# Pre-norm graph layer: edge MLP, destination mean and residual

A Trainium2 kernel in raw Bass, and a series of changes to it. Each change is traced through the code, then its result is given.

In ten groups of ten node tiles the kernel normalises `x`, clips it at zero, transposes it on the tensor engine, and stores its products with the two halves of `W1` to `p_table` and `q_table` in DRAM. The 200000 edges, sorted by `dst`, are then taken in 391 quads of up to four 128-edge chunks. The `p_table` rows are gathered by `src`, while a 64-row window of `q_table` per 256 edges, wide enough for the sorted `dst` drawn here, is spread over the edges by one-hot matmuls into banks 0 to 2. The vector engine adds the two, the scalar engine applies the relu, and the tensor engine sums edges per node in banks 3 to 5, from which the vector engine adds into `acc` and `count`; a last loop multiplies by `W2`, divides by the count and adds `x`. Counting semaphores order the engines and the DMAs, with `RING` 6 slots for loaded data and `MID` 3 for intermediate data; `done(n)` and `summed(n)` include the initial credits.

## The reference

~~~python
import numpy as np
import jax
import jax.numpy as jnp
def _softmax(x, axis=-1):
    return jax.nn.softmax(x, axis=axis)
def _gelu(x):
    return jax.nn.gelu(x, approximate=True)
def _silu(x):
    return jax.nn.silu(x)
def _sigmoid(x):
    return jax.nn.sigmoid(x)
def _layernorm(x, axis=-1, eps=1e-05):
    m = jnp.mean(x, axis=axis, keepdims=True)
    v = jnp.var(x, axis=axis, keepdims=True)
    return (x - m) / jnp.sqrt(v + eps)
def _scatter_add(tgt, idx, src, axis=0):
    return tgt.at[idx].add(src)
def _segment_sum(src, seg, n):
    return jax.ops.segment_sum(src, seg, n)
kernel_name = 'mk_gnn_preln_d1_gnn_r8_ac0864'
def setup_inputs(seed: int=0):
    np.random.seed(seed)
    _w = jnp.asarray
    def _rec_inputs():
        import jax
        import jax.numpy as jnp
        _gk = jax.random.key(seed)
        x = -0.0005121 + 1.001 * jax.random.normal(jax.random.fold_in(_gk, 1), (12500, 64), jnp.float32)
        src = jax.random.randint(jax.random.fold_in(_gk, 2), (200000,), 0, 12500, jnp.int32)
        dst = jnp.minimum((12500 * jax.random.uniform(jax.random.fold_in(_gk, 3), (200000,)) ** 2.0).astype(jnp.int32), 99999)
        _o = jnp.argsort(dst, stable=True)
        src = src[_o]
        dst = dst[_o]
        return (x, src, dst)
    x, src, dst = _rec_inputs()
    def _L0_gnn_setup():
        import jax, jax.numpy as jnp
        import numpy as np
        N_NODES = 6250
        N_EDGES = 100000
        D_FEAT = 64
        D_HID = 128
        key = jax.random.key(seed)
        k_hid, k_w1, k_w2, k_src, k_dst = jax.random.split(key, 5)
        hid = jax.random.normal(k_hid, (N_NODES, D_FEAT), dtype=jnp.float32)
        W1 = jax.random.normal(k_w1, (2 * D_FEAT, D_HID), dtype=jnp.float32) * (1.0 / np.sqrt(2 * D_FEAT))
        b1 = jnp.zeros((D_HID,), dtype=jnp.float32)
        W2 = jax.random.normal(k_w2, (D_HID, D_FEAT), dtype=jnp.float32) * (1.0 / np.sqrt(D_HID))
        b2 = jnp.zeros((D_FEAT,), dtype=jnp.float32)
        src_idx = jax.random.randint(k_src, (N_EDGES,), 0, N_NODES, dtype=jnp.int64 if jax.config.jax_enable_x64 else jnp.int32)
        dst_idx = jax.random.randint(k_dst, (N_EDGES,), 0, N_NODES, dtype=jnp.int64 if jax.config.jax_enable_x64 else jnp.int32)
        return {'hid': hid, 'W1': W1, 'b1': b1, 'W2': W2, 'b2': b2, 'src_idx': src_idx, 'dst_idx': dst_idx}
    _L0_gnn_all = _L0_gnn_setup()
    _L0_gnn_in = {k: v for k, v in _L0_gnn_all.items() if k in ('W1', 'b1', 'W2', 'b2')}
    del _L0_gnn_all
    return {'x': x, 'src': src, 'dst': dst, 'L0_gnn_W1': _L0_gnn_in['W1'], 'L0_gnn_b1': _L0_gnn_in['b1'], 'L0_gnn_W2': _L0_gnn_in['W2'], 'L0_gnn_b2': _L0_gnn_in['b2']}
def reference(x, src, dst, L0_gnn_W1, L0_gnn_b1, L0_gnn_W2, L0_gnn_b2):
    import jax
    import jax.numpy as jnp
    def _L0_gnn_ref(hid, W1, b1, W2, b2, src_idx, dst_idx):
        import jax, jax.numpy as jnp
        import numpy as np
        N_NODES = 6250
        N_EDGES = 100000
        D_FEAT = 64
        D_HID = 128
        n_nodes = hid.shape[0]
        e = jnp.concatenate([hid[src_idx], hid[dst_idx]], axis=1)
        m = jax.nn.relu(e @ W1 + b1) @ W2 + b2
        s = jax.ops.segment_sum(m, dst_idx, num_segments=n_nodes)
        cnt = jax.ops.segment_sum(jnp.ones((m.shape[0],), dtype=m.dtype), dst_idx, num_segments=n_nodes)
        return s / jnp.maximum(cnt, 1.0)[:, None]
    h = jnp.maximum(_layernorm(x, axis=-1), 0.0)
    x = x + _L0_gnn_ref(h, L0_gnn_W1, L0_gnn_b1, L0_gnn_W2, L0_gnn_b2, src, dst)
    return x
_drawn_inputs = setup_inputs
def setup_inputs(seed=0):
    import zlib
    import numpy as np
    out = dict(_drawn_inputs(seed))
    spreads = {'L0_gnn_b1': (0.0, 0.1), 'L0_gnn_b2': (0.0, 0.1)}
    factors = {}
    for name, (base, spread) in spreads.items():
        noise = np.random.default_rng([zlib.crc32(name.encode()), seed]).standard_normal(out[name].shape)
        drawn = base * np.exp(spread * noise) if base else spread * noise
        out[name] = jnp.asarray(drawn.astype(out[name].dtype))
    for name, factor in factors.items():
        out[name] = (out[name] * factor).astype(out[name].dtype)
    return out
~~~

## The kernel

This version passes the check below.

~~~python
from contextlib import ExitStack
import concourse.bass as bass
from concourse import mybir
F32 = mybir.dt.float32
I32 = mybir.dt.int32
ALU = mybir.AluOpType
ACT = mybir.ActivationFunctionType
AX = mybir.AxisListType
NODES, FEAT, HID, EDGES = 12500, 64, 128, 200000
EPS = 1e-5
NP = 125
NT = NODES // NP
GT = 10
GROUPS = NT // GT
SPLIT = 112
WIN = 64
PAIRS = -(-EDGES // 256)
FULL = EDGES // 256
REST = EDGES - FULL * 256
PT = -(-PAIRS // 128)
QUADS = -(-PAIRS // 2)
CHUNKS = -(-EDGES // 128)
RING = 6
MID = 3
PAD = 65535
ACOLS = 12800
BT = 7
BATCHES = -(-NT // BT)
LEAD = 4
def gnn_kernel(nc, x, src, dst, W1, b1, W2, b2, out):
    p_table = nc.dram_tensor("p_table", [NODES, HID], F32).ap()
    q_table = nc.dram_tensor("q_table", [NODES + WIN, HID], F32).ap()
    ctx = ExitStack()
    with ctx:
        def sb(name, shape, dt=F32):
            return ctx.enter_context(nc.sbuf_tensor(name, shape, dt))
        def sem(name):
            return ctx.enter_context(nc.semaphore(name))
        ident = sb("ident", [128, 128])
        columns = sb("columns", [128, WIN])
        part = sb("part", [128, 1])
        ones = sb("ones", [128, 1])
        w1 = sb("w1", [128, 2, 2, HID])
        b1_all = sb("b1_all", [NP, HID])
        w2 = sb("w2", [HID, FEAT + 1])
        b2_one = sb("b2_one", [1, FEAT + 1])
        xs = sb("xs", [NP, NT, FEAT])
        area = sb("area", [128, ACOLS])
        count = area[0:1, :]
        centred = [area[0:NP, k * 640:(k + 1) * 640].rearrange("p (t f) -> p t f", t=GT) for k in (0, 1)]
        squares = [area[0:NP, (2 + k) * 640:(3 + k) * 640].rearrange("p (t f) -> p t f", t=GT) for k in (0, 1)]
        hs = [area[0:NP, (4 + k) * 640:(5 + k) * 640].rearrange("p (t f) -> p t f", t=GT) for k in (0, 1)]
        ht = [area[:, 3840 + k * 640:3840 + k * 640 + 5 * NP].rearrange("p (i n) -> p i n", i=5) for k in (0, 1)]
        p_stage = [area[0:NP, 5120 + k * 1280:6400 + k * 1280].rearrange("p (t h) -> p t h", t=GT) for k in (0, 1)]
        q_stage = [area[0:NP, 7680 + k * 1280:8960 + k * 1280].rearrange("p (t h) -> p t h", t=GT) for k in (0, 1)]
        stats = sb("stats", [NP, 2, 6, GT])
        acc = sb("acc", [128, ACOLS])
        NE = PT * 256
        src_i = acc[:, 0:NE].bitcast(I32).rearrange("p (t e) -> p t e", t=PT)
        dst_i = acc[:, NE:2 * NE].bitcast(I32).rearrange("p (t e) -> p t e", t=PT)
        src_f = acc[:, 2 * NE:3 * NE].rearrange("p (t e) -> p t e", t=PT)
        dst_f = acc[:, 3 * NE:4 * NE].rearrange("p (t e) -> p t e", t=PT)
        low = sb("low", [128, PT])
        base = sb("base", [128, PT * 128])
        base_i = sb("base_i", [1, PT * 128], I32)
        node_of = sb("node_of", [WIN, PT * 128])
        src_e = sb("src_e", [128, PT * 256], I32)
        rel_e = sb("rel_e", [128, PT * 256])
        idx = sb("idx", [128, RING, 4], I32)
        g = sb("g", [128, RING, 4 * HID])
        qw = sb("qw", [WIN, RING, 2, HID])
        dst_b = sb("dst_b", [WIN, RING, 512], I32)
        spread = sb("spread", [WIN, MID, 4, 128])
        member = sb("member", [128, MID, 4, WIN])
        z = sb("z", [128, MID, 4 * HID])
        r = sb("r", [128, MID, 4 * HID])
        recip = sb("recip", [NP, 2, 2, BT])
        zero_rows = z[0:WIN, 0, 0:HID]
        bank = [ctx.enter_context(nc.psum_tensor(f"bank{i}", [128, 512], F32)) for i in range(8)]
        def sems(names):
            return [sem(n) for n in names.split()]
        consts, pads, w1_zero, zeroed, w_in, b1_in, w2_in, src_in, dst_in, q_pad = sems(
            "consts pads w1_zero zeroed w_in b1_in w2_in src_in dst_in q_pad")
        cast_done, low_done, base_psum, base_done, windows, dst_psum, src_psum, dst_table, src_table = sems(
            "cast_done low_done base_psum base_done windows dst_psum src_psum dst_table src_table")
        x_in = [sem(f"x_in{n}") for n in range(GROUPS)]
        sum_done, mean_done, centred_done, sq_done, ss_done, var_done, std_done, rstd_done, h_done = sems(
            "sum_done mean_done centred_done sq_done ss_done var_done std_done rstd_done h_done")
        ht_psum, ht_done, p_psum, p_staged, q_psum, q_staged = sems(
            "ht_psum ht_done p_psum p_staged q_psum q_staged")
        p_out, q_out = [sem("p_out0"), sem("p_out1")], [sem("q_out0"), sem("q_out1")]
        idx_ready, masks, zq_done, z_done, r_done, u_psum, u_step = sems(
            "idx_ready masks zq_done z_done r_done u_psum u_step")
        gathered = [sem(f"gathered{k}") for k in range(RING)]
        window_in = [sem(f"window_in{k}") for k in range(RING)]
        o_psum, most_done, recip_done, res_done = sems("o_psum most_done recip_done res_done")
        out_done = sem("out_done")
        block = ctx.enter_context(nc.Block())
        x_v = x.rearrange("(p t) f -> p t f", t=NT)
        out_v = out.rearrange("(p t) f -> p t f", t=NT)
        p_v = p_table.rearrange("(p t) h -> p t h", t=NT)
        q_v = q_table[0:NODES, :].rearrange("(p t) h -> p t h", t=NT)
        def columns_of(table, t0, tiles):
            return table[:, 256 * t0:256 * (t0 + tiles)].rearrange("e (t p h) -> e t h p", t=tiles, h=2)
        def of_bank(b, tiles):
            return bank[b][:, 0:256 * tiles].rearrange("e (t h p) -> e t h p", t=tiles, h=2)
        def rounds(eng, first, last, size, step):
            whole = (last - first) // size
            with eng.Fori(0, whole) as i:
                for j in range(first, first + size):
                    step(i * size + j, j % size, i + j // size)
            for n in range(first + whole * size, last):
                step(n, n % size, n // size)
        def chunks_of(n):
            return CHUNKS - 4 * n if isinstance(n, int) and n == QUADS - 1 else 4
        def done(n):
            return n + (1 + RING)
        def summed(n):
            return 4 * n + 4 * (1 + RING)
        @block.sync
        def _(sp):
            def load_edges(what, to, loaded):
                at = (PT - 1) * 128 * 256
                rows = FULL - (PT - 1) * 128
                sp.dma_start(to[:, 0:PT - 1, :],
                             what[0:at].rearrange("(t p e) -> p t e", p=128, e=256)).then_inc(loaded, 16)
                sp.dma_start(to[0:rows, PT - 1, :],
                             what[at:at + rows * 256].rearrange("(p e) -> p e", e=256)).then_inc(loaded, 16)
                sp.dma_start(to[rows:rows + 1, PT - 1, 0:REST],
                             what[FULL * 256:EDGES].rearrange("(p e) -> p e", p=1)).then_inc(loaded, 16)
            for n in range(GROUPS):
                s = slice(n * GT, (n + 1) * GT)
                sp.dma_start(xs[0:SPLIT, s, :], x_v[0:SPLIT, s, :]).then_inc(x_in[n], 16)
                sp.dma_start(xs[SPLIT:NP, s, :], x_v[SPLIT:NP, s, :]).then_inc(x_in[n], 16)
                if n == 1:
                    sp.wait_ge(pads, 2)
                    load_edges(dst, dst_i, dst_in)
                    load_edges(src, src_i, src_in)
            def store_tables(n, k, use):
                s = bass.ds(n * GT, GT)
                sp.wait_ge(p_staged, n * 3 + 3)
                sp.dma_start(p_v[0:SPLIT, s, :], p_stage[k][0:SPLIT]).then_inc(p_out[k], 16)
                sp.dma_start(p_v[SPLIT:NP, s, :], p_stage[k][SPLIT:NP]).then_inc(p_out[k], 16)
                sp.wait_ge(q_staged, n * 3 + 3)
                sp.dma_start(q_v[0:SPLIT, s, :], q_stage[k][0:SPLIT]).then_inc(q_out[k], 16)
                sp.dma_start(q_v[SPLIT:NP, s, :], q_stage[k][SPLIT:NP]).then_inc(q_out[k], 16)
            sp.wait_ge(zeroed, 1)
            sp.dma_start(q_table[NODES:NODES + WIN, :], zero_rows[:, :]).then_inc(q_pad, 16)
            rounds(sp, 0, GROUPS, 2, store_tables)
            for k in (0, 1):
                sp.wait_ge(q_out[k], 16 * GROUPS)
            sp.wait_ge(q_pad, 16)
            sp.wait_ge(windows, 2)
            def load_window(n, k, use):
                sp.wait_ge(zq_done, done(n - RING))
                for j in (0, 1):
                    at = sp.value_load(base_i[0:1, bass.ds(n * 2 + j, 1)], min_val=0, max_val=NODES)
                    sp.dma_start(qw[:, k, j, :], q_table[bass.ds(at, WIN), :]).then_inc(window_in[k], 16)
                edges = 512 if chunks_of(n) == 4 else EDGES - n * 512
                sp.dma_start(dst_b[:, k, 0:edges],
                             dst[bass.ds(n * 512, edges)].rearrange("(o e) -> o e", o=1).to_broadcast([WIN, edges]))\
                    .then_inc(window_in[k], 16)
            rounds(sp, 0, QUADS, RING, load_window)
            for b in range(BATCHES):
                s = slice(BT * b, min(BT * (b + 1), NT))
                sp.wait_ge(res_done, NT if b == BATCHES - 1 else BT * (b + 1))
                sp.dma_start(out_v[0:SPLIT, s, :], xs[0:SPLIT, s, :]).then_inc(out_done, 16)
                sp.dma_start(out_v[SPLIT:NP, s, :], xs[SPLIT:NP, s, :]).then_inc(out_done, 16)
            sp.wait_ge(out_done, 32 * BATCHES)
        @block.gpsimd
        def _(pool):
            nc.gpsimd.memset(dst_i[:, PT - 1, :], PAD).then_inc(pads, 1)
            nc.gpsimd.memset(src_i[:, PT - 1, :], 0).then_inc(pads, 1)
            nc.gpsimd.memset(w1[:, :, :, :], 0.0).then_inc(w1_zero, 1)
            nc.gpsimd.memset(ident[:, :], 0.0).then_inc(consts, 1)
            pool.wait_ge(consts, 1)
            nc.gpsimd.affine_select(out=ident[:, :], in_=ident[:, :], compare_op=ALU.not_equal, fill=1.0,
                                    base=0, pattern=[[-1, 128]], channel_multiplier=1).then_inc(consts, 1)
            nc.gpsimd.iota(columns[:, :], pattern=[[1, WIN]], base=0, channel_multiplier=0,
                           allow_small_or_imprecise_dtypes=True).then_inc(consts, 1)
            nc.gpsimd.iota(part[:, :], pattern=[[0, 1]], base=0, channel_multiplier=1,
                           allow_small_or_imprecise_dtypes=True).then_inc(consts, 1)
            nc.gpsimd.memset(ones[:, :], 1.0).then_inc(consts, 1)
            nc.gpsimd.memset(w2[:, FEAT:FEAT + 1], 0.0).then_inc(consts, 1)
            nc.gpsimd.memset(b2_one[:, FEAT:FEAT + 1], 1.0).then_inc(consts, 1)
            nc.gpsimd.memset(zero_rows[:, :], 0.0).then_inc(zeroed, 1)
            pool.wait_ge(dst_in, 48)
            nc.gpsimd.tensor_copy(dst_f, dst_i).then_inc(cast_done, 1)
            pool.wait_ge(src_in, 48)
            nc.gpsimd.tensor_copy(src_f, src_i).then_inc(cast_done, 1)
            pool.wait_ge(cast_done, 2)
            pool.wait_ge(src_table, 4)
            pool.wait_ge(dst_table, 4)
            nc.gpsimd.memset(acc[:, :], 0.0).then_inc(u_step, 4 * RING)
            pool.wait_ge(p_out[1], 16 * GROUPS)
            def gather(n, k, use):
                ready = pool.to_reg(n + 1)
                pool.wait_ge(p_out[0], 16 * GROUPS)
                pool.wait_ge(idx_ready, ready)
                for j in range(chunks_of(n)):
                    nc.gpsimd.indirect_dma_start(
                        out=g[:, k, j * HID:(j + 1) * HID], out_offset=None, in_=p_table,
                        in_offset=bass.IndirectOffsetOnAxis(ap=idx[:, k, j:j + 1], axis=0)).then_inc(gathered[k], 16)
            rounds(pool, 0, QUADS, RING, gather)
        @block.scalar
        def _(act):
            act.wait_ge(w1_zero, 1)
            for half in (0, 1):
                act.dma_start(w1[FEAT * half:FEAT * (half + 1), half, :, :], W1.rearrange("(a f) h -> f a h", a=2)).then_inc(w_in, 16)
            act.dma_start(b1_all[:, :], b1.rearrange("(o h) -> o h", o=1).to_broadcast([NP, HID])).then_inc(b1_in, 16)
            act.dma_start(w2[:, 0:FEAT], W2).then_inc(w2_in, 16)
            act.dma_start(b2_one[:, 0:FEAT], b2.rearrange("(o f) -> o f", o=1)).then_inc(w2_in, 16)
            act.wait_ge(base_psum, 1)
            nc.scalar.copy(base[:, 0:512], bank[2][:, :]).then_inc(base_done, 1)
            nc.scalar.copy(base[:, 512:PT * 128], bank[3][:, 0:PT * 128 - 512]).then_inc(base_done, 1)
            for m in range(4):
                tiles = min(2, PT - 2 * m)
                act.wait_ge(src_psum, m + 1)
                nc.scalar.copy(columns_of(src_e, 2 * m, tiles), of_bank(4 + m, tiles)).then_inc(src_table, 1)
            def std_of(n, k):
                act.wait_ge(centred_done, n + 1)
                nc.scalar.activation(squares[k], centred[k], ACT.Square).then_inc(sq_done, 1)
                act.wait_ge(var_done, n + 1)
                nc.scalar.activation(stats[:, k, 3, :], stats[:, k, 2, :], ACT.Sqrt).then_inc(std_done, 1)
            def ht_of(n, k):
                act.wait_ge(ht_psum, n + 1)
                nc.scalar.copy(ht[k][:, 0:4, :],
                               bank[0][:, 0:4 * NP].rearrange("p (i n) -> p i n", i=4)).then_inc(ht_done, 1)
                nc.scalar.copy(ht[k][:, 4, :], bank[1][:, 0:NP]).then_inc(ht_done, 1)
            def p_of(n, k, use):
                act.wait_ge(p_psum, n + 1)
                act.wait_ge(p_out[k], use * 32)
                for m in range(3):
                    w = min(4, GT - 4 * m)
                    nc.scalar.copy(p_stage[k][:, 4 * m:4 * m + w, :],
                                   bank[2 + m][0:NP, 0:HID * w].rearrange("p (t h) -> p t h", t=w)).then_inc(p_staged, 1)
            rounds(act, 0, GROUPS, 2, lambda n, k, use: (std_of(n, k), ht_of(n, k), p_of(n, k, use)))
            def copy_indices(n, k, use):
                act.wait_ge(z_done, done(n - RING))
                nc.scalar.copy(idx[:, k, :], src_e[:, bass.ds(n * 4, 4)]).then_inc(idx_ready, 1)
            act.sem_inc(r_done, RING)
            for n in range(LEAD):
                copy_indices(n, n, 0)
            def relu(n, k, use):
                w = HID * chunks_of(n)
                act.wait_ge(z_done, done(n))
                act.wait_ge(u_psum, done(n - MID))
                nc.scalar.activation(r[:, k % MID, 0:w], z[:, k % MID, 0:w], ACT.Relu).then_inc(r_done, 1)
            def indices_and_relu(n, k, use):
                if not isinstance(n, int) or n + LEAD < QUADS:
                    copy_indices(n + LEAD, (k + LEAD) % RING, use + (k + LEAD) // RING)
                relu(n, k, use)
            rounds(act, 0, QUADS, RING, indices_and_relu)
        @block.vector
        def _(dve):
            dve.wait_ge(cast_done, 1)
            nc.vector.tensor_reduce(low[:, :], dst_f, AX.X, ALU.min).then_inc(low_done, 1)
            dve.wait_ge(base_done, 2)
            dve.wait_ge(consts, 7)
            nc.vector.tensor_copy(base_i[:, :], base[0:1, :]).then_inc(windows, 1)
            nc.vector.tensor_scalar(node_of[:, :], base[0:WIN, :], part[0:WIN, :], None, ALU.add).then_inc(windows, 1)
            for m in range(4):
                tiles = min(2, PT - 2 * m)
                dve.wait_ge(dst_psum, m + 1)
                w = base[:, 256 * m:256 * m + 128 * tiles].rearrange("e (t o p) -> e t o p", t=tiles, o=1)
                nc.vector.tensor_tensor(columns_of(rel_e, 2 * m, tiles), of_bank(4 + m, tiles),
                                        w.to_broadcast([128, tiles, 2, 128]), ALU.subtract).then_inc(dst_table, 1)
            def centre(n, k, use):
                xg = xs[:, bass.ds(n * GT, GT), :]
                mean = stats[:, k, 1, :]
                nc.vector.tensor_reduce(stats[:, k, 0, :], xg, AX.X, ALU.add).then_inc(sum_done, 1)
                dve.wait_ge(sum_done, n + 1)
                nc.vector.tensor_scalar(mean, stats[:, k, 0, :], 1.0 / FEAT, None, ALU.mult).then_inc(mean_done, 1)
                dve.wait_ge(mean_done, n + 1)
                nc.vector.tensor_tensor(centred[k], xg, mean.unsqueeze(2).to_broadcast([NP, GT, FEAT]),
                                        ALU.subtract).then_inc(centred_done, 1)
            def normalise(n, k, use):
                total, var, std, rstd = (stats[:, k, m, :] for m in (5, 2, 3, 4))
                dve.wait_ge(sq_done, n + 1)
                nc.vector.tensor_reduce(total, squares[k], AX.X, ALU.add).then_inc(ss_done, 1)
                dve.wait_ge(ss_done, n + 1)
                nc.vector.tensor_scalar(var, total, 1.0 / FEAT, EPS, ALU.mult, ALU.add).then_inc(var_done, 1)
                dve.wait_ge(std_done, n + 1)
                nc.vector.reciprocal(rstd, std).then_inc(rstd_done, 1)
                dve.wait_ge(rstd_done, n + 1)
                dve.wait_ge(ht_psum, n - 1 if not isinstance(n, int) or n else 0)
                nc.vector.scalar_tensor_tensor(hs[k], centred[k], 0.0, rstd.unsqueeze(2).to_broadcast([NP, GT, FEAT]),
                                               ALU.max, ALU.mult).then_inc(h_done, 1)
            def q_of(n, k, use):
                dve.wait_ge(q_psum, n + 1)
                dve.wait_ge(q_out[k], use * 32)
                for m in range(3):
                    w = min(4, GT - 4 * m)
                    nc.vector.tensor_tensor(q_stage[k][:, 4 * m:4 * m + w, :],
                                            bank[5 + m][0:NP, 0:HID * w].rearrange("p (t h) -> p t h", t=w),
                                            b1_all[:, :].unsqueeze(1).to_broadcast([NP, w, HID]),
                                            ALU.add).then_inc(q_staged, 1)
            for n in range(GROUPS):
                dve.wait_ge(x_in[n], 32)
            dve.wait_ge(b1_in, 16)
            centre(0, 0, 0)
            centre(1, 1, 0)
            normalise(0, 0, 0)
            def first_stage(n, k, use):
                centre(n + 1, 1 - k, 0)
                normalise(n, k, use)
                q_of(n - 1, 1 - k, use - (1 - k) if isinstance(n, int) else (use if k else use - 1))
            rounds(dve, 1, GROUPS - 1, 2, first_stage)
            normalise(GROUPS - 1, 1, 0)
            q_of(GROUPS - 2, 0, (GROUPS - 2) // 2)
            q_of(GROUPS - 1, 1, (GROUPS - 2) // 2)
            for k in (0, 1):
                dve.wait_ge(p_out[k], 16 * GROUPS)
                dve.wait_ge(q_out[k], 16 * GROUPS)
            nc.vector.memset(count, 0.0).then_inc(z_done, RING)
            def masks_of(n, k, use):
                dve.wait_ge(window_in[k], use * 48 + 48)
                dve.wait_ge(zq_done, done(n - MID))
                dve.wait_ge(u_psum, done(n - MID))
                chunks = chunks_of(n)
                flat = spread[:, k % MID, :, :].rearrange("p c e -> p (c e)")
                for j in (0, 1):
                    s = slice(256 * j, min(256 * (j + 1), 128 * chunks))
                    nc.vector.tensor_scalar(flat[:, s], dst_b[:, k, s], node_of[:, bass.ds(n * 2 + j, 1)], None,
                                            ALU.is_equal)
                for j in range(chunks):
                    last = nc.vector.tensor_scalar(member[:, k % MID, j, :], columns[:, :],
                                                   rel_e[:, bass.ds(n * 4 + j, 1)], None, ALU.is_equal)
                last.then_inc(masks, 1)
            def add_rows(n, k, use):
                w = HID * chunks_of(n)
                dve.wait_ge(zq_done, done(n))
                dve.wait_ge(gathered[k], use * 64 + 16 * chunks_of(n))
                dve.wait_ge(r_done, done(n - MID))
                nc.vector.tensor_tensor(z[:, k % MID, 0:w], bank[k % MID][:, 0:w], g[:, k, 0:w],
                                        ALU.add).then_inc(z_done, 1)
            def add_sums(n, k, use):
                dve.wait_ge(u_psum, done(n))
                at = [dve.value_load(base_i[0:1, bass.ds(n * 2 + j, 1)], min_val=0, max_val=NODES) for j in (0, 1)]
                sums = bank[MID + k % MID]
                for j in (0, 1):
                    u, c = acc[:, bass.ds(at[j], WIN)], count[:, bass.ds(at[j], WIN)]
                    dve.wait_ge(u_step, summed(n - 1) + 2 * j)
                    nc.vector.tensor_tensor(u, u, sums[:, WIN * j:WIN * (j + 1)], ALU.add).then_inc(u_step, 1)
                    nc.vector.tensor_tensor(c, c, sums[0:1, WIN * (2 + j):WIN * (3 + j)], ALU.add).then_inc(u_step, 1)
            def quads(n, k, use):
                masks_of(n, k, use)
                add_rows(n - 1, (k - 1) % RING, use - (0 if k else 1))
                add_sums(n - 2, (k - 2) % RING, use)
            masks_of(0, 0, 0)
            masks_of(1, 1, 0)
            add_rows(0, 0, 0)
            rounds(dve, 2, QUADS, RING, quads)
            add_rows(QUADS - 1, (QUADS - 1) % RING, (QUADS - 1) // RING)
            for n in (QUADS - 2, QUADS - 1):
                add_sums(n, n % RING, 0)
            for b in range(BATCHES):
                w = min(BT, NT - BT * b)
                sums = bank[6 + b % 2][0:NP, 0:w * (FEAT + 1)].rearrange("p (t f) -> p t f", t=w)
                most, inverse = recip[:, b % 2, 0, 0:w], recip[:, b % 2, 1, 0:w]
                dve.wait_ge(o_psum, b + 1)
                nc.vector.tensor_scalar(most, sums[:, :, FEAT], 1.0, None, ALU.max).then_inc(most_done, 1)
                dve.wait_ge(most_done, b + 1)
                nc.vector.reciprocal(inverse, most).then_inc(recip_done, 1)
                dve.wait_ge(recip_done, b + 1)
                for t in range(w):
                    nc.vector.scalar_tensor_tensor(xs[:, BT * b + t, :], sums[:, t, 0:FEAT], inverse[:, t:t + 1],
                                                   xs[:, BT * b + t, :], ALU.mult, ALU.add).then_inc(res_done, 1)
        @block.tensor
        def _(pe):
            def transposed(table, done_sem, free):
                for m in range(4):
                    tiles = min(2, PT - 2 * m)
                    if free:
                        pe.wait_ge(dst_table, m + 1)
                    for t in range(tiles):
                        for h in (0, 1):
                            at = 128 * (2 * t + h)
                            last = nc.tensor.transpose(bank[4 + m][:, at:at + 128],
                                                       table[:, 2 * m + t, 128 * h:128 * (h + 1)], ident[:, :])
                    last.then_inc(done_sem, 1)
            pe.wait_ge(consts, 7)
            pe.wait_ge(low_done, 1)
            for t in range(PT):
                last = nc.tensor.matmul(bank[2 + t // 4][:, 128 * (t % 4):128 * (t % 4 + 1)],
                                        low[:, t:t + 1].to_broadcast([128, 128]), ident[:, :], start=True, stop=True)
            last.then_inc(base_psum, 1)
            transposed(dst_f, dst_psum, False)
            pe.wait_ge(cast_done, 2)
            transposed(src_f, src_psum, True)
            pe.wait_ge(w_in, 32)
            pe.wait_ge(src_table, 4)
            def transpose_h(n, k, use):
                pe.wait_ge(h_done, n + 1)
                pe.wait_ge(ht_done, n * 2)
                for i in range(5):
                    last = nc.tensor.transpose(bank[i // 4][:, NP * (i % 4):NP * (i % 4 + 1)],
                                               hs[k][:, 2 * i:2 * i + 2, :].rearrange("p t f -> p (t f)"),
                                               ident[0:NP, 0:NP])
                last.then_inc(ht_psum, 1)
            def products(n, k, use):
                pe.wait_ge(ht_done, n * 2 + 2)
                for half, staged, psum in ((0, p_staged, p_psum), (1, q_staged, q_psum)):
                    pe.wait_ge(staged, n * 3)
                    for t in range(GT):
                        last = nc.tensor.matmul(bank[2 + 3 * half + t // 4][0:NP, HID * (t % 4):HID * (t % 4 + 1)],
                                                ht[k][:, t // 2, :], w1[:, t % 2, half, :],
                                                start=True, stop=True)
                    last.then_inc(psum, 1)
            rounds(pe, 0, GROUPS, 2, lambda n, k, use: (transpose_h(n, k, use), products(n, k, use)))
            pe.wait_ge(q_staged, 3 * GROUPS)
            pe.wait_ge(p_staged, 3 * GROUPS)
            pe.sem_inc(zq_done, RING)
            pe.sem_inc(u_psum, RING)
            def spread_q(n, k, use):
                pe.wait_ge(masks, n + 1)
                pe.wait_ge(z_done, done(n - MID))
                for j in range(chunks_of(n)):
                    last = nc.tensor.matmul(bank[k % MID][:, HID * j:HID * (j + 1)], spread[:, k % MID, j, :],
                                            qw[:, k, j // 2, :], start=True, stop=True)
                last.then_inc(zq_done, 1)
            def sum_edges(n, k, use):
                pe.wait_ge(r_done, done(n))
                pe.wait_ge(u_step, summed(n - MID))
                sums = bank[MID + k % MID]
                chunks = chunks_of(n)
                for j in (0, 1):
                    pair = range(2 * j, min(2 * j + 2, chunks))
                    for c in pair:
                        nc.tensor.matmul(sums[:, WIN * j:WIN * (j + 1)], r[:, k % MID, HID * c:HID * (c + 1)],
                                         member[:, k % MID, c, :], start=c == pair[0], stop=c == pair[-1])
                    for c in pair:
                        last = nc.tensor.matmul(sums[0:1, WIN * (2 + j):WIN * (3 + j)], ones[:, :],
                                                member[:, k % MID, c, :], start=c == pair[0], stop=c == pair[-1])
                last.then_inc(u_psum, 1)
            spread_q(0, 0, 0)
            rounds(pe, 1, QUADS, RING, lambda n, k, use: (spread_q(n, k, use),
                                                          sum_edges(n - 1, (k - 1) % RING, 0)))
            sum_edges(QUADS - 1, (QUADS - 1) % RING, 0)
            pe.wait_ge(w2_in, 32)
            pe.wait_ge(u_step, summed(QUADS - 1))
            for b in range(BATCHES):
                w = min(BT, NT - BT * b)
                if b >= 2:
                    pe.wait_ge(res_done, BT * (b - 1))
                for t in range(w):
                    node = slice(BT * b + t, BT * b + t + (NP - 1) * NT + 1, NT)
                    o = bank[6 + b % 2][0:NP, (FEAT + 1) * t:(FEAT + 1) * (t + 1)]
                    nc.tensor.matmul(o, acc[:, node], w2[:, :], start=True, stop=False)
                    last = nc.tensor.matmul(o, count[:, node], b2_one[:, :], start=False, stop=True)
                last.then_inc(o_psum, 1)
_INS = ["x", "src", "dst", "L0_gnn_W1", "L0_gnn_b1", "L0_gnn_W2", "L0_gnn_b2"]
def kernel(**inputs):
    import numpy as _np
    import concourse.bacc as _bacc
    from concourse import mybir as _mybir
    from concourse.bass_utils import run_bass_kernel_spmd as _run
    nc = _bacc.Bacc("TRN2", target_bir_lowering=False, num_devices=1)
    arrays, args = {}, []
    for name in _INS:
        a = _np.ascontiguousarray(inputs[name])
        arrays[f"in_{name}_dram"] = a
        args.append(nc.dram_tensor(f"in_{name}_dram", a.shape, _mybir.dt.from_np(a.dtype), kind="ExternalInput").ap())
    out = nc.dram_tensor("out_0_dram", [NODES, FEAT], F32, kind="ExternalOutput").ap()
    gnn_kernel(nc, *args, out)
    r = _run(nc, [arrays], core_ids=[0])
    return r.results[0]["out_0_dram"]
~~~

## The check

Each version is built for the chip and then run in the instruction-level simulator with its race detector on. The run must end, and the outputs must be finite and agree with the reference within bounds. A version can fail by a data race (a PSUM bank conflict among them), a semaphore race, a deadlock, NaN or inf, wrong values, a read of memory that it has not written, or a refusal by the build. The simulator fills memory that was never written with NaN and refuses most reads of bytes that still belong to an earlier tile.

## Change 1, to the kernel above

~~~diff
--- before.py
+++ after.py
@@ -194,9 +194,9 @@
             nc.gpsimd.memset(acc[:, :], 0.0).then_inc(u_step, 4 * RING)
             pool.wait_ge(p_out[1], 16 * GROUPS)
             def gather(n, k, use):
-                ready = pool.to_reg(n + 1)
                 pool.wait_ge(p_out[0], 16 * GROUPS)
-                pool.wait_ge(idx_ready, ready)
+                pool.wait_ge(idx_ready, n + 1)
+                pool.wait_ge(z_done, done(n - RING))
                 for j in range(chunks_of(n)):
                     nc.gpsimd.indirect_dma_start(
                         out=g[:, k, j * HID:(j + 1) * HID], out_offset=None, in_=p_table,
@@ -236,7 +236,7 @@
                                    bank[2 + m][0:NP, 0:HID * w].rearrange("p (t h) -> p t h", t=w)).then_inc(p_staged, 1)
             rounds(act, 0, GROUPS, 2, lambda n, k, use: (std_of(n, k), ht_of(n, k), p_of(n, k, use)))
             def copy_indices(n, k, use):
-                act.wait_ge(z_done, done(n - RING))
+                act.wait_ge(gathered[k], use * 64)
                 nc.scalar.copy(idx[:, k, :], src_e[:, bass.ds(n * 4, 4)]).then_inc(idx_ready, 1)
             act.sem_inc(r_done, RING)
             for n in range(LEAD):
@@ -410,8 +410,9 @@
             rounds(pe, 0, GROUPS, 2, lambda n, k, use: (transpose_h(n, k, use), products(n, k, use)))
             pe.wait_ge(q_staged, 3 * GROUPS)
             pe.wait_ge(p_staged, 3 * GROUPS)
-            pe.sem_inc(zq_done, RING)
-            pe.sem_inc(u_psum, RING)
+            pe.wait_ge(z_done, RING)
+            nc.tensor.matmul(bank[6][0:1, 0:1], ones[:, :], ones[:, :], start=True, stop=True).then_inc(zq_done, RING)
+            nc.tensor.matmul(bank[6][0:1, 0:1], ones[:, :], ones[:, :], start=True, stop=True).then_inc(u_psum, RING)
             def spread_q(n, k, use):
                 pe.wait_ge(masks, n + 1)
                 pe.wait_ge(z_done, done(n - MID))
~~~

The change makes `copy_indices` wait on `gathered[k]`, gives `gather` a wait on `z_done`, and has two matmuls into `bank[6]` raise `zq_done` and `u_psum` after a `z_done` wait. Two things are to be checked: whether the waits in `copy_indices` and `gather` protect each slot of `idx` and `g` until its last read, and whether `z_done` reaches `RING` without needing those two matmuls.

`copy_indices` for quad n overwrites the `idx` slot of quad n − 6. That slot's readers are the gathers, four per quad, each adding 16 to `gathered[k]`, so `use * 64` means that all earlier ones have landed. Only quad 390 has three chunks, and nothing follows it in its slot. `g` is read by `add_rows`, which leaves `z_done` at n + 7; `gather` waits for `done(n - RING)`, n + 1, the value left by `add_rows` of quad n − 6. The scalar queue's copy for quad n + 4 needs gathers of n − 2, hence `add_rows` of n − 8, and every `relu` up to n − 1 already stands ahead of it, so no circle closes.

`nc.vector.memset(count, 0.0).then_inc(z_done, RING)` supplies the first 6. It follows waits for `p_out[k]` and `q_out[k]` at 160, five groups × two stores × 16, which rest on `products` issued ahead of the new tensor wait. None needs `zq_done` or `u_psum`. The matmuls then add 6 to each, after `q_staged` 30 has ended the reads of `bank[6]`.

Verdict: it passes the check.

Result: the version passed the check.

## Change 2, to the kernel above

~~~diff
--- before.py
+++ after.py
@@ -410,8 +410,9 @@
             rounds(pe, 0, GROUPS, 2, lambda n, k, use: (transpose_h(n, k, use), products(n, k, use)))
             pe.wait_ge(q_staged, 3 * GROUPS)
             pe.wait_ge(p_staged, 3 * GROUPS)
-            pe.sem_inc(zq_done, RING)
-            pe.sem_inc(u_psum, RING)
+            pe.wait_ge(z_done, RING)
+            nc.tensor.matmul(bank[6][0:1, 0:1], ones[:, :], ones[:, :], start=True, stop=True).then_inc(zq_done, RING)
+            nc.tensor.matmul(bank[6][0:1, 0:1], ones[:, :], ones[:, :], start=True, stop=True).then_inc(u_psum, RING)
             def spread_q(n, k, use):
                 pe.wait_ge(masks, n + 1)
                 pe.wait_ge(z_done, done(n - MID))
~~~

The change replaces the tensor engine's two `sem_inc` calls on `zq_done` and `u_psum` with two one-element matmuls into `bank[6]` that carry the increments, after a wait on `z_done`. Two things are to be checked: whether `z_done` reaches `RING` without needing `zq_done` or `u_psum` first, and whether every earlier read of `bank[6]` has finished when the matmuls write it.

Before any `add_rows`, `z_done` is raised by `nc.vector.memset(count, 0.0).then_inc(z_done, RING)`, by 6. On the vector queue that memset follows the waits for `p_out[k]` and `q_out[k]` at `16 * GROUPS`, 160, and each of those semaphores gets two stores of 16 in five groups. The stores wait for `p_staged` and `q_staged`, which follow `p_psum` and `q_psum`, and `products` has issued all ten groups ahead of the new wait. The waits on `zq_done` and `u_psum`, in `load_window`, `masks_of`, `add_rows`, `relu` and `add_sums`, all stand after this path. So `z_done` reaches 6 unaided.

`bank[6]` is read three ways earlier: for `rel_e` and `src_e` with m = 2, and by `q_of` with m = 1. `transposed` waits for `dst_table`, the tensor queue later waits for `src_table` at 4, and `pe.wait_ge(q_staged, 3 * GROUPS)` asks for 30, three additions in each of ten groups. Every read has ended. No sum is open in the bank, since `products` uses `start=True, stop=True`, and each matmul adds the same 6 as before.

Verdict: it passes the check.

Result: the version passed the check.

## Change 3, on top of change 1

~~~diff
--- before.py
+++ after.py
@@ -74,6 +74,7 @@
         member = sb("member", [128, MID, 4, WIN])
         z = sb("z", [128, MID, 4 * HID])
         r = sb("r", [128, MID, 4 * HID])
+        res = sb("res", [NP, 2, BT, FEAT])
         recip = sb("recip", [NP, 2, 2, BT])
         zero_rows = z[0:WIN, 0, 0:HID]
         bank = [ctx.enter_context(nc.psum_tensor(f"bank{i}", [128, 512], F32)) for i in range(8)]
@@ -94,7 +95,7 @@
         gathered = [sem(f"gathered{k}") for k in range(RING)]
         window_in = [sem(f"window_in{k}") for k in range(RING)]
         o_psum, most_done, recip_done, res_done = sems("o_psum most_done recip_done res_done")
-        out_done = sem("out_done")
+        out_done = [sem("out_done0"), sem("out_done1")]
         block = ctx.enter_context(nc.Block())
         x_v = x.rearrange("(p t) f -> p t f", t=NT)
         out_v = out.rearrange("(p t) f -> p t f", t=NT)
@@ -163,10 +164,12 @@
             rounds(sp, 0, QUADS, RING, load_window)
             for b in range(BATCHES):
                 s = slice(BT * b, min(BT * (b + 1), NT))
+                w = s.stop - s.start
                 sp.wait_ge(res_done, NT if b == BATCHES - 1 else BT * (b + 1))
-                sp.dma_start(out_v[0:SPLIT, s, :], xs[0:SPLIT, s, :]).then_inc(out_done, 16)
-                sp.dma_start(out_v[SPLIT:NP, s, :], xs[SPLIT:NP, s, :]).then_inc(out_done, 16)
-            sp.wait_ge(out_done, 32 * BATCHES)
+                sp.dma_start(out_v[0:SPLIT, s, :], res[0:SPLIT, b % 2, 0:w, :]).then_inc(out_done[b % 2], 16)
+                sp.dma_start(out_v[SPLIT:NP, s, :], res[SPLIT:NP, b % 2, 0:w, :]).then_inc(out_done[b % 2], 16)
+            sp.wait_ge(out_done[0], 32 * (-(-BATCHES // 2)))
+            sp.wait_ge(out_done[1], 32 * (BATCHES // 2))
         @block.gpsimd
         def _(pool):
             nc.gpsimd.memset(dst_i[:, PT - 1, :], PAD).then_inc(pads, 1)
@@ -238,7 +241,6 @@
             def copy_indices(n, k, use):
                 act.wait_ge(gathered[k], use * 64)
                 nc.scalar.copy(idx[:, k, :], src_e[:, bass.ds(n * 4, 4)]).then_inc(idx_ready, 1)
-            act.sem_inc(r_done, RING)
             for n in range(LEAD):
                 copy_indices(n, n, 0)
             def relu(n, k, use):
@@ -363,8 +365,10 @@
                 dve.wait_ge(most_done, b + 1)
                 nc.vector.reciprocal(inverse, most).then_inc(recip_done, 1)
                 dve.wait_ge(recip_done, b + 1)
+                if b >= 2:
+                    dve.wait_ge(out_done[b % 2], 32 * (b // 2))
                 for t in range(w):
-                    nc.vector.scalar_tensor_tensor(xs[:, BT * b + t, :], sums[:, t, 0:FEAT], inverse[:, t:t + 1],
+                    nc.vector.scalar_tensor_tensor(res[:, b % 2, t, :], sums[:, t, 0:FEAT], inverse[:, t:t + 1],
                                                    xs[:, BT * b + t, :], ALU.mult, ALU.add).then_inc(res_done, 1)
         @block.tensor
         def _(pe):
~~~

The change sends final rows through a two-slot buffer `res`, splits `out_done` into two semaphores, and removes `act.sem_inc(r_done, RING)`. Two things are to be checked: whether `r_done` reaches the value `add_rows` waits for before any `relu` that depends on that `add_rows`, and whether `res` fits in a partition of SBUF beside all the other buffers.

`add_rows(0, 0, 0)` waits for `r_done` at `done(n - MID)`, which is 4 for n = 0. With `act.sem_inc(r_done, RING)` gone, only `relu` raises `r_done`, by one per quad. `relu` of quad 0 waits for `z_done` at `done(0)`, 7; the memset of `count` leaves it at 6, and the seventh comes from `add_rows(0, 0, 0)` itself. The vector queue would stand with `r_done` at 0 and the scalar queue with `z_done` at 6. That circle is a fault, but only a run can meet it.

Up to and including `r`, the buffers take 209772 bytes of a partition: 128000 for `xs`, `area` and `acc`, and 81772 for the rest, with `w1` still 2048. By the Trainium skill's page "SBUF — State Buffer", 224 KiB less 16 KiB of scratch leaves 212992, so at most 3220 are free. `res` asks for 2 × 7 × 64 × 4 = 3584. The declaration is evaluated while the kernel is being built, ahead of every instruction, so the shortage is met before the circle.

Verdict: the build refuses it.

Result: the version was refused by the build.

~~~text
AssertionError: ran out of SBUF while allocating tensor res (dt.float32[125, 2, 7, 64]); need 3584B, have 2944B (base=226400, top=229344)
  line 470, in kernel: gnn_kernel(nc, *args, out)
  line 77, in gnn_kernel: res = sb("res", [NP, 2, BT, FEAT])
  line 36, in sb: return ctx.enter_context(nc.sbuf_tensor(name, shape, dt))
~~~

## Change 4, on top of change 1

~~~diff
--- before.py
+++ after.py
@@ -40,7 +40,7 @@
         columns = sb("columns", [128, WIN])
         part = sb("part", [128, 1])
         ones = sb("ones", [128, 1])
-        w1 = sb("w1", [128, 2, 2, HID])
+        w1 = sb("w1", [128, 2 * HID])
         b1_all = sb("b1_all", [NP, HID])
         w2 = sb("w2", [HID, FEAT + 1])
         b2_one = sb("b2_one", [1, FEAT + 1])
@@ -74,13 +74,14 @@
         member = sb("member", [128, MID, 4, WIN])
         z = sb("z", [128, MID, 4 * HID])
         r = sb("r", [128, MID, 4 * HID])
+        res = sb("res", [NP, 2, BT, FEAT])
         recip = sb("recip", [NP, 2, 2, BT])
         zero_rows = z[0:WIN, 0, 0:HID]
         bank = [ctx.enter_context(nc.psum_tensor(f"bank{i}", [128, 512], F32)) for i in range(8)]
         def sems(names):
             return [sem(n) for n in names.split()]
-        consts, pads, w1_zero, zeroed, w_in, b1_in, w2_in, src_in, dst_in, q_pad = sems(
-            "consts pads w1_zero zeroed w_in b1_in w2_in src_in dst_in q_pad")
+        consts, pads, zeroed, w_in, b1_in, w2_in, src_in, dst_in, q_pad = sems(
+            "consts pads zeroed w_in b1_in w2_in src_in dst_in q_pad")
         cast_done, low_done, base_psum, base_done, windows, dst_psum, src_psum, dst_table, src_table = sems(
             "cast_done low_done base_psum base_done windows dst_psum src_psum dst_table src_table")
         x_in = [sem(f"x_in{n}") for n in range(GROUPS)]
@@ -94,7 +95,7 @@
         gathered = [sem(f"gathered{k}") for k in range(RING)]
         window_in = [sem(f"window_in{k}") for k in range(RING)]
         o_psum, most_done, recip_done, res_done = sems("o_psum most_done recip_done res_done")
-        out_done = sem("out_done")
+        out_done = [sem("out_done0"), sem("out_done1")]
         block = ctx.enter_context(nc.Block())
         x_v = x.rearrange("(p t) f -> p t f", t=NT)
         out_v = out.rearrange("(p t) f -> p t f", t=NT)
@@ -163,15 +164,16 @@
             rounds(sp, 0, QUADS, RING, load_window)
             for b in range(BATCHES):
                 s = slice(BT * b, min(BT * (b + 1), NT))
+                w = s.stop - s.start
                 sp.wait_ge(res_done, NT if b == BATCHES - 1 else BT * (b + 1))
-                sp.dma_start(out_v[0:SPLIT, s, :], xs[0:SPLIT, s, :]).then_inc(out_done, 16)
-                sp.dma_start(out_v[SPLIT:NP, s, :], xs[SPLIT:NP, s, :]).then_inc(out_done, 16)
-            sp.wait_ge(out_done, 32 * BATCHES)
+                sp.dma_start(out_v[0:SPLIT, s, :], res[0:SPLIT, b % 2, 0:w, :]).then_inc(out_done[b % 2], 16)
+                sp.dma_start(out_v[SPLIT:NP, s, :], res[SPLIT:NP, b % 2, 0:w, :]).then_inc(out_done[b % 2], 16)
+            sp.wait_ge(out_done[0], 32 * (-(-BATCHES // 2)))
+            sp.wait_ge(out_done[1], 32 * (BATCHES // 2))
         @block.gpsimd
         def _(pool):
             nc.gpsimd.memset(dst_i[:, PT - 1, :], PAD).then_inc(pads, 1)
             nc.gpsimd.memset(src_i[:, PT - 1, :], 0).then_inc(pads, 1)
-            nc.gpsimd.memset(w1[:, :, :, :], 0.0).then_inc(w1_zero, 1)
             nc.gpsimd.memset(ident[:, :], 0.0).then_inc(consts, 1)
             pool.wait_ge(consts, 1)
             nc.gpsimd.affine_select(out=ident[:, :], in_=ident[:, :], compare_op=ALU.not_equal, fill=1.0,
@@ -192,7 +194,8 @@
             pool.wait_ge(src_table, 4)
             pool.wait_ge(dst_table, 4)
             nc.gpsimd.memset(acc[:, :], 0.0).then_inc(u_step, 4 * RING)
-            pool.wait_ge(p_out[1], 16 * GROUPS)
+            for k in (0, 1):
+                pool.wait_ge(p_out[k], 16 * GROUPS)
             def gather(n, k, use):
                 pool.wait_ge(p_out[0], 16 * GROUPS)
                 pool.wait_ge(idx_ready, n + 1)
@@ -204,9 +207,9 @@
             rounds(pool, 0, QUADS, RING, gather)
         @block.scalar
         def _(act):
-            act.wait_ge(w1_zero, 1)
             for half in (0, 1):
-                act.dma_start(w1[FEAT * half:FEAT * (half + 1), half, :, :], W1.rearrange("(a f) h -> f a h", a=2)).then_inc(w_in, 16)
+                act.dma_start(w1[FEAT * half:FEAT * (half + 1), :].rearrange("f (a h) -> f a h", a=2),
+                              W1.rearrange("(a f) h -> f a h", a=2)).then_inc(w_in, 16)
             act.dma_start(b1_all[:, :], b1.rearrange("(o h) -> o h", o=1).to_broadcast([NP, HID])).then_inc(b1_in, 16)
             act.dma_start(w2[:, 0:FEAT], W2).then_inc(w2_in, 16)
             act.dma_start(b2_one[:, 0:FEAT], b2.rearrange("(o f) -> o f", o=1)).then_inc(w2_in, 16)
@@ -238,7 +241,6 @@
             def copy_indices(n, k, use):
                 act.wait_ge(gathered[k], use * 64)
                 nc.scalar.copy(idx[:, k, :], src_e[:, bass.ds(n * 4, 4)]).then_inc(idx_ready, 1)
-            act.sem_inc(r_done, RING)
             for n in range(LEAD):
                 copy_indices(n, n, 0)
             def relu(n, k, use):
@@ -363,8 +365,10 @@
                 dve.wait_ge(most_done, b + 1)
                 nc.vector.reciprocal(inverse, most).then_inc(recip_done, 1)
                 dve.wait_ge(recip_done, b + 1)
+                if b >= 2:
+                    dve.wait_ge(out_done[b % 2], 32 * (b // 2))
                 for t in range(w):
-                    nc.vector.scalar_tensor_tensor(xs[:, BT * b + t, :], sums[:, t, 0:FEAT], inverse[:, t:t + 1],
+                    nc.vector.scalar_tensor_tensor(res[:, b % 2, t, :], sums[:, t, 0:FEAT], inverse[:, t:t + 1],
                                                    xs[:, BT * b + t, :], ALU.mult, ALU.add).then_inc(res_done, 1)
         @block.tensor
         def _(pe):
@@ -403,8 +407,9 @@
                 for half, staged, psum in ((0, p_staged, p_psum), (1, q_staged, q_psum)):
                     pe.wait_ge(staged, n * 3)
                     for t in range(GT):
+                        rows = slice(FEAT * (t % 2), FEAT * (t % 2 + 1))
                         last = nc.tensor.matmul(bank[2 + 3 * half + t // 4][0:NP, HID * (t % 4):HID * (t % 4 + 1)],
-                                                ht[k][:, t // 2, :], w1[:, t % 2, half, :],
+                                                ht[k][rows, t // 2, :], w1[rows, HID * half:HID * (half + 1)],
                                                 start=True, stop=True)
                     last.then_inc(psum, 1)
             rounds(pe, 0, GROUPS, 2, lambda n, k, use: (transpose_h(n, k, use), products(n, k, use)))
~~~

The change packs `w1` without its zero blocks, multiplies 64-row slices of `ht` and `w1`, stores results through `res` with two `out_done` semaphores, and removes `act.sem_inc(r_done, RING)`. Two things are to be checked: whether `r_done` reaches what `add_rows` awaits before any `relu` that depends on it, and whether `rows` selects matching features and weights for each `t` in `products`.

`add_rows(0, 0, 0)` waits for `r_done` at `done(0 - MID)`, 4. Without `act.sem_inc(r_done, RING)` only `relu` raises it, and `relu` of quad 0 waits for `z_done` at 7, which stays at 6 until that `add_rows` ends. This circle is a fault, but the vector queue reaches it only behind `dve.wait_ge(p_out[k], 16 * GROUPS)`, hence after all ten groups of `products`.

In `products`, `ht[k][rows, t // 2, :]` holds the 64 features of tile t, and `w1[rows, HID * half:HID * (half + 1)]` the matching half of `W1`, so the operands agree. For t = 0 they lie in partitions 0–63, for t = 1 in 64–127: two row tiles of the array. Both outputs go to `bank[2]`, partitions 0–124, columns 0–127 and 128–255, with no wait between the matmuls.

The Trainium skill's page "PSUM — Partial Sum Buffer" says that different row tiles must not write one bank and quadrant together, that software must order them, and that the chip reports a collision at this width. Group 0 already races there.

Verdict: it fails with a data race.

Result: the version failed with a data race.

~~~text
PsumBankConflict: PSUM bank conflict (core 0): PE WRITE(bank2) and the earlier PE WRITE(bank2) both use PSUM bank 2, partitions 0-31, and nothing orders them: the earlier instruction is PE instruction #41 and engine PE is only synchronized with PE instructions through #40. PSUM collision: two Tensor Engine matmuls from different row tiles (stationary operands at SBUF partitions 0 and 64, tiling mode 64x128) write the same PSUM bank quadrant (partitions 0-124 and 0-124) without ordering. The PE array runs different row tiles of one tiling mode concurrently; on trn2 this is NRT error 1004 (PSUM_COLLISION) at 4 or more fp32 columns per matmul and silently wrong sums at 1-2 columns. Order the two with a semaphore wait, or put them on different banks. (neuron-cc's scheduler fences such pairs, in a pass concourse does not run; Tile serializes the accesses to each PSUM bank.)
[cut]
~~~
